# A change to a kernel

A Trainium2 kernel in Tile for eight cores. Each change is traced through the code before it is run; then its result is given, and at the end why.

## The reference

~~~python
import numpy as np
import jax
import jax.numpy as jnp
def _softmax(x, axis=-1):
    return jax.nn.softmax(x, axis=axis)
def _gelu(x):
    return jax.nn.gelu(x, approximate=True)
def _silu(x):
    return jax.nn.silu(x)
def _sigmoid(x):
    return jax.nn.sigmoid(x)
def _layernorm(x, axis=-1, eps=1e-05):
    m = jnp.mean(x, axis=axis, keepdims=True)
    v = jnp.var(x, axis=axis, keepdims=True)
    return (x - m) / jnp.sqrt(v + eps)
def _scatter_add(tgt, idx, src, axis=0):
    return tgt.at[idx].add(src)
def _segment_sum(src, seg, n):
    return jax.ops.segment_sum(src, seg, n)
kernel_name = 'mk_macaron_d1_jaxref_r8_bac1ad'
def setup_float32(seed: int=0):
    np.random.seed(seed)
    _w = jnp.asarray
    def _L0_attn_setup():
        import jax, jax.numpy as jnp
        import numpy as np
        N_HEADS = 16
        EPS = 1e-06
        key = jax.random.key(0)
        ks = jax.random.split(key, 10)
        B, T, D = (2, 256, 128)
        x = jax.random.normal(ks[0], (B, T, D), dtype=jnp.float32)
        norm_w = jnp.ones((D,), dtype=jnp.float32)
        bound = float(np.sqrt(6.0 / (D + D)))
        def lin(k):
            return jax.random.uniform(k, (D, D), dtype=jnp.float32, minval=-bound, maxval=bound)
        Wq, Wk, Wv, Wo = (lin(ks[1]), lin(ks[2]), lin(ks[3]), lin(ks[4]))
        bq = jnp.zeros((D,), dtype=jnp.float32)
        bk = jnp.zeros((D,), dtype=jnp.float32)
        bv = jnp.zeros((D,), dtype=jnp.float32)
        bo = jnp.zeros((D,), dtype=jnp.float32)
        return {'x': x, 'norm_w': norm_w, 'Wq': Wq, 'bq': bq, 'Wk': Wk, 'bk': bk, 'Wv': Wv, 'bv': bv, 'Wo': Wo, 'bo': bo}
    _L0_attn_in = _L0_attn_setup()
    def _L0_ffn_setup():
        import jax, jax.numpy as jnp
        import numpy as np
        D_MODEL = 128
        MLP_DIM = 512
        N_EXPERTS = 8
        B, T = (4, 128)
        key = jax.random.key(0)
        ks = jax.random.split(key, 7)
        scale_in = (1.0 / D_MODEL) ** 0.5
        scale_out = (1.0 / MLP_DIM) ** 0.5
        bound_g = (1.0 / D_MODEL) ** 0.5
        w_gate = jax.random.uniform(ks[0], (D_MODEL, N_EXPERTS), minval=-bound_g, maxval=bound_g, dtype=jnp.float32)
        b_gate = jax.random.uniform(ks[1], (N_EXPERTS,), minval=-bound_g, maxval=bound_g, dtype=jnp.float32)
        W1 = jax.random.uniform(ks[2], (N_EXPERTS, D_MODEL, MLP_DIM), minval=-scale_in, maxval=scale_in, dtype=jnp.float32)
        b1 = jnp.zeros((N_EXPERTS, MLP_DIM), dtype=jnp.float32)
        W2 = jax.random.uniform(ks[3], (N_EXPERTS, MLP_DIM, D_MODEL), minval=-scale_out, maxval=scale_out, dtype=jnp.float32)
        b2 = jnp.zeros((N_EXPERTS, D_MODEL), dtype=jnp.float32)
        x = jax.random.normal(ks[4], (B, T, D_MODEL), dtype=jnp.float32)
        return {'x': x, 'w_gate': w_gate, 'b_gate': b_gate, 'W1': W1, 'b1': b1, 'W2': W2, 'b2': b2}
    _L0_ffn_in = _L0_ffn_setup()
    _d = {'L0_attn_x': _L0_attn_in['x'], 'L0_attn_norm_w': _L0_attn_in['norm_w'], 'L0_attn_Wq': _L0_attn_in['Wq'], 'L0_attn_bq': _L0_attn_in['bq'], 'L0_attn_Wk': _L0_attn_in['Wk'], 'L0_attn_bk': _L0_attn_in['bk'], 'L0_attn_Wv': _L0_attn_in['Wv'], 'L0_attn_bv': _L0_attn_in['bv'], 'L0_attn_Wo': _L0_attn_in['Wo'], 'L0_attn_bo': _L0_attn_in['bo'], 'L0_ffn_w_gate': _L0_ffn_in['w_gate'], 'L0_ffn_b_gate': _L0_ffn_in['b_gate'], 'L0_ffn_W1': _L0_ffn_in['W1'], 'L0_ffn_b1': _L0_ffn_in['b1'], 'L0_ffn_W2': _L0_ffn_in['W2'], 'L0_ffn_b2': _L0_ffn_in['b2']}
    _x0 = _d['L0_attn_x']
    _d['L0_attn_x'] = jax.random.normal(jax.random.fold_in(jax.random.key(0), 1), (8, 256, 128), dtype=_x0.dtype)
    del _x0
    return _d
def reference_float32(L0_attn_x, L0_attn_norm_w, L0_attn_Wq, L0_attn_bq, L0_attn_Wk, L0_attn_bk, L0_attn_Wv, L0_attn_bv, L0_attn_Wo, L0_attn_bo, L0_ffn_w_gate, L0_ffn_b_gate, L0_ffn_W1, L0_ffn_b1, L0_ffn_W2, L0_ffn_b2):
    def _L0_attn_ref(x, norm_w, Wq, bq, Wk, bk, Wv, bv, Wo, bo):
        import jax, jax.numpy as jnp
        import numpy as np
        N_HEADS = 16
        EPS = 1e-06
        B, T, D = x.shape
        H = N_HEADS
        hd = D // H
        xn = x * jax.lax.rsqrt(jnp.mean(x * x, axis=-1, keepdims=True) + EPS) * norm_w
        q = (xn @ Wq.T + bq).reshape(B, T, H, hd).transpose(0, 2, 1, 3)
        k = (xn @ Wk.T + bk).reshape(B, T, H, hd).transpose(0, 2, 1, 3)
        v = (xn @ Wv.T + bv).reshape(B, T, H, hd).transpose(0, 2, 1, 3)
        scale = 1.0 / jnp.sqrt(jnp.asarray(hd, dtype=x.dtype))
        scores = jnp.einsum('bhqd,bhkd->bhqk', q, k) * scale
        causal = jnp.triu(jnp.ones((T, T), dtype=bool), k=1)
        scores = jnp.where(causal, jnp.asarray(-jnp.inf, dtype=scores.dtype), scores)
        attn = jax.nn.softmax(scores, axis=-1)
        out = jnp.einsum('bhqk,bhkd->bhqd', attn, v)
        out = out.transpose(0, 2, 1, 3).reshape(B, T, D)
        out = out @ Wo.T + bo
        return xn + out
    def _L0_ffn_ref(x, w_gate, b_gate, W1, b1, W2, b2):
        import jax, jax.numpy as jnp
        import numpy as np
        D_MODEL = 128
        MLP_DIM = 512
        N_EXPERTS = 8
        B, T = (4, 128)
        b, t, d = x.shape
        x_flat = x.reshape(b * t, d)
        logits = x_flat @ w_gate + b_gate
        probs = jax.nn.softmax(logits, axis=-1)
        route_p = jnp.max(probs, axis=-1)
        route_idx = jnp.argmax(probs, axis=-1)
        h = jnp.einsum('nd,edm->enm', x_flat, W1) + b1[:, None, :]
        h = jax.nn.relu(h)
        y = jnp.einsum('enm,emd->end', h, W2) + b2[:, None, :]
        n = b * t
        out = y[route_idx, jnp.arange(n)] * route_p[:, None]
        return out.reshape(b, t, d)
    x = L0_attn_x
    x = x + 0.5 * _L0_ffn_ref(_layernorm(x, axis=-1), L0_ffn_w_gate, L0_ffn_b_gate, L0_ffn_W1, L0_ffn_b1, L0_ffn_W2, L0_ffn_b2)
    x = x + _L0_attn_ref(_layernorm(x, axis=-1), L0_attn_norm_w, L0_attn_Wq, L0_attn_bq, L0_attn_Wk, L0_attn_bk, L0_attn_Wv, L0_attn_bv, L0_attn_Wo, L0_attn_bo)
    x = x + 0.5 * _L0_ffn_ref(_layernorm(x, axis=-1), L0_ffn_w_gate, L0_ffn_b_gate, L0_ffn_W1, L0_ffn_b1, L0_ffn_W2, L0_ffn_b2)
    return x
_drawn_inputs = setup_float32
def setup_float32(seed=0):
    import zlib
    import numpy as np
    out = dict(_drawn_inputs(seed))
    spreads = {'L0_attn_norm_w': (1.0, 0.2),
     'L0_attn_bq': (0.0, 0.8),
     'L0_attn_bk': (0.0, 0.8),
     'L0_attn_bv': (0.0, 0.1),
     'L0_attn_bo': (0.0, 0.1),
     'L0_ffn_b1': (0.0, 0.8),
     'L0_ffn_b2': (0.0, 0.424)}
    factors = {'L0_ffn_b_gate': 6.653}
    for name, (base, spread) in spreads.items():
        noise = np.random.default_rng([zlib.crc32(name.encode()), seed]).standard_normal(out[name].shape)
        drawn = base * np.exp(spread * noise) if base else spread * noise
        out[name] = jnp.asarray(drawn.astype(out[name].dtype))
    for name, factor in factors.items():
        out[name] = (out[name] * factor).astype(out[name].dtype)
    return out
def setup_inputs():
    return {k: jnp.asarray(v).astype(jnp.bfloat16) for k, v in setup_float32(0).items()}
def reference(**inputs):
    out = reference_float32(**{k: v.astype(jnp.float32) for k, v in inputs.items()})
    return jax.tree.map(lambda v: v.astype(jnp.bfloat16), out)
~~~

## The kernel

This version passes the check below. Lines that stand in the diff are not repeated here, as marked.

~~~python
# ... lines 1 to 26 stand in the diff
            return psA.tile(list(shape), dt, name=name, tag="A")
# ... lines 28 to 280 stand in the diff
        ffn(x2, mine, "b")
        every = const.tile([128, 8, 256], BF16, name="every")
        with tc.collective(replica_groups=[list(range(8))], shared_outs=[every[:]], sems=1) as cc:
# ... lines 284 to 289 stand in the diff
~~~

## The check

Each version is built for the chip and then run in the instruction-level simulator with its race detector on. The run must end, and the outputs must be finite and agree with the reference within bounds. A version can fail by a data race, a semaphore race, a deadlock, NaN or inf, wrong values, a read of memory that it has not written, or a refusal by the build. The simulator fills memory that was never written with NaN and refuses most reads of bytes that still belong to an earlier tile. Tile gives a tile its slot at its first write; tiles of one tag take their slots in the order in which the code first writes them, while other ready work may be reordered; a deadlock over slots is found when the kernel is built.

## Change 1, to the kernel above

~~~diff
--- before.py
+++ after.py
@@ -1,26 +1,25 @@
+from contextlib import ExitStack
 from concourse import mybir, masks
-import concourse.bass as bass
 FP32 = mybir.dt.float32
 BF16 = mybir.dt.bfloat16
-U32 = mybir.dt.uint32
+I32 = mybir.dt.int32
 ALU = mybir.AluOpType
 ACT = mybir.ActivationFunctionType
 AX = mybir.AxisListType
 E = 8
 H = 16
-NEG = -1.0e30
-DVE_EXPERTS = (1, 3, 5, 7)
+DVE_MT = (2, 1, 2, 1, 2, 1, 2, 1)
 def input_shard_spec():
     return {"L0_attn_x": (("core_a", "core_b", "hbm"), None, None)}
 def kernel(tc, ins, outs):
     nc = tc.nc
     out = outs[0]
     x_in = ins["L0_attn_x"]
-    from contextlib import ExitStack
-    with ExitStack() as es:
+    es = ExitStack()
+    with es:
         const = es.enter_context(tc.sbuf_pool(name="const", bufs=1))
-        work = es.enter_context(tc.sbuf_pool(name="work", bufs=2))
-        hpool = es.enter_context(tc.sbuf_pool(name="hp", bufs=3))
+        work = es.enter_context(tc.sbuf_pool(name="work", bufs=1))
+        hpool = es.enter_context(tc.sbuf_pool(name="hp", bufs=4))
         psA = es.enter_context(tc.psum_pool(name="psA", bufs=3))
         psB = es.enter_context(tc.psum_pool(name="psB", bufs=2))
         def A(name, shape=(128, 1024), dt=FP32):
@@ -28,253 +27,244 @@
         def B(name, shape=(128, 512), dt=FP32):
             return psB.tile(list(shape), dt, name=name, tag="B")
         xbf = const.tile([128, 2, 128], BF16, name="xbf")
-        nc.sync.dma_start(out=xbf[:], in_=x_in[0].rearrange("(t p) d -> p t d", p=128))
+        nc.sync.dma_start(out=xbf[:], in_=x_in[0].rearrange("(p t) d -> p t d", t=2))
         wg = const.tile([128, E], BF16, name="wg")
-        nc.sync.dma_start(out=wg[:], in_=ins["L0_ffn_w_gate"][:, :])
+        nc.scalar.dma_start(out=wg[:], in_=ins["L0_ffn_w_gate"][:, :])
         bg = const.tile([1, E], BF16, name="bg")
-        nc.sync.dma_start(out=bg[:], in_=ins["L0_ffn_b_gate"][:].rearrange("(o e) -> o e", o=1))
+        nc.scalar.dma_start(out=bg[:], in_=ins["L0_ffn_b_gate"][:].rearrange("(o e) -> o e", o=1))
         b1r = const.tile([E, 512], BF16, name="b1r")
-        nc.sync.dma_start(out=b1r[:], in_=ins["L0_ffn_b1"][:, :])
+        nc.gpsimd.dma_start(out=b1r[:], in_=ins["L0_ffn_b1"][:, :])
         b2r = const.tile([E, 128], BF16, name="b2r")
-        nc.sync.dma_start(out=b2r[:], in_=ins["L0_ffn_b2"][:, :])
+        nc.gpsimd.dma_start(out=b2r[:], in_=ins["L0_ffn_b2"][:, :])
         W1 = const.tile([128, E, 512], BF16, name="W1")
         W2 = const.tile([128, E, 4, 128], BF16, name="W2")
+        wqkvo = const.tile([128, 4, 128], BF16, name="wqkvo")
+        brow = const.tile([4, 128], BF16, name="brow")
+        nw = const.tile([128, 128], BF16, name="nw")
         for e in range(0, E, 2):
             nc.sync.dma_start(out=W1[:, e:e + 2, :], in_=ins["L0_ffn_W1"][e:e + 2].rearrange("e d m -> d e m"))
-            nc.gpsimd.dma_start(out=W2[:, e:e + 2], in_=ins["L0_ffn_W2"][e:e + 2].rearrange("e (p t) d -> p e t d", t=4))
-        wqkvo = const.tile([128, 4, 128], BF16, name="wqkvo")
+            nc.sync.dma_start(out=W2[:, e:e + 2], in_=ins["L0_ffn_W2"][e:e + 2].rearrange("e (p t) d -> p e t d", t=4))
+        for j, nm in enumerate(("bq", "bk", "bv", "bo")):
+            nc.gpsimd.dma_start(out=brow[j:j + 1, :], in_=ins["L0_attn_" + nm][:].rearrange("(o e) -> o e", o=1))
         for j, nm in enumerate(("Wq", "Wk", "Wv", "Wo")):
-            nc.sync.dma_start(out=wqkvo[:, j, :], in_=ins["L0_attn_" + nm][:, :])
-        brow = const.tile([1, 4, 128], BF16, name="brow")
-        for j, nm in enumerate(("bq", "bk", "bv", "bo")):
-            nc.sync.dma_start(out=brow[:, j, :], in_=ins["L0_attn_" + nm][:].rearrange("(o e) -> o e", o=1))
-        nw = const.tile([128, 128], BF16, name="nw")
-        nc.sync.dma_start(out=nw[:], in_=ins["L0_attn_norm_w"][:].rearrange("(o e) -> o e", o=1).to_broadcast([128, 128]))
+            nc.gpsimd.dma_start(out=wqkvo[:, j, :], in_=ins["L0_attn_" + nm][:, :])
+        nc.gpsimd.dma_start(out=nw[:], in_=ins["L0_attn_norm_w"][:].rearrange("(o e) -> o e", o=1).to_broadcast([128, 128]))
+        mhalf = const.tile([128, 2], FP32, name="mhalf")
+        nc.vector.memset(mhalf[:], -0.5)
         ident = const.tile([128, 128], BF16, name="ident")
-        masks.make_identity(nc, ident[:])
+        nc.gpsimd.memset(ident[:], 0.0)
+        nc.gpsimd.affine_select(out=ident[:], in_=ident[:], compare_op=ALU.not_equal, fill=1.0, base=0,
+                                pattern=[[-1, 128]], channel_multiplier=1)
         identf = const.tile([128, 128], FP32, name="identf")
-        nc.vector.tensor_copy(identf[:], ident[:])
-        ones = const.tile([1, 256], BF16, name="ones")
+        ones = const.tile([1, 128], BF16, name="ones")
         nc.vector.memset(ones[:], 1.0)
+        keep = const.tile([128, 128], BF16, name="keep")
+        nc.gpsimd.memset(keep[:], 1.0)
+        nc.gpsimd.affine_select(out=keep[:], in_=keep[:], compare_op=ALU.is_ge, fill=0.0, base=0,
+                                pattern=[[1, 128]], channel_multiplier=-1)
+        va = const.tile([128, 2, H, 9], BF16, name="va")
+        nc.gpsimd.memset(va[:], 1.0)
+        def rsqrt(var, eps, nm):
+            v = work.tile([128, 2], FP32, name="v" + nm)
+            r = work.tile([128, 2], FP32, name="r" + nm)
+            nc.vector.tensor_scalar(v[:], var, eps[0], eps[1], ALU.mult, ALU.add)
+            nc.gpsimd.tensor_tensor(r[:], v[:], mhalf[:], ALU.pow)
+            return r
+        def layer_stats(x32, eps, nm):
+            st = work.tile([128, 2, 6], FP32, name="st" + nm)
+            mv = work.tile([128, 2, 2], FP32, name="mv" + nm)
+            for t in range(2):
+                nc.vector.bn_stats(out=st[:, t, :], in_=x32[:, t, :])
+            for t in range(2):
+                nc.vector.bn_aggr(out=mv[:, t, :], in_=st[:, t, :])
+            return mv, rsqrt(mv[:, :, 1], eps, nm)
+        def transposed(src, nm, natural=False):
+            pt = B("pt" + nm, (128, 2, 128), BF16)
+            for t in range(2):
+                nc.tensor.transpose(pt[:, t, :], src[:, t, :], ident[:])
+            if natural:
+                xT = work.tile([128, 256], BF16, name="xN" + nm)
+                nc.vector.tensor_copy(xT[:].rearrange("d (p t) -> d t p", t=2), pt[:])
+                return xT
+            xT = work.tile([128, 2, 128], BF16, name="xT" + nm)
+            nc.vector.tensor_copy(xT[:], pt[:])
+            return xT
+        def ffn(x32, dst, nm, setup=None):
+            mv, rs = layer_stats(x32, (1.0, 1e-5), nm)
+            xn32 = work.tile([128, 2, 128], FP32, name="xn32" + nm)
+            hi = work.tile([128, 2, 128], BF16, name="hi" + nm)
+            lo = work.tile([128, 2, 128], BF16, name="lo" + nm)
+            for t in range(2):
+                nc.vector.tensor_scalar(hi[:, t, :], x32[:, t, :], mv[:, t, 0:1], rs[:, t:t + 1], ALU.subtract, ALU.mult)
+            xT = transposed(hi, nm)
+            for t in range(2):
+                nc.vector.tensor_scalar(xn32[:, t, :], x32[:, t, :], mv[:, t, 0:1], rs[:, t:t + 1], ALU.subtract, ALU.mult)
+            nc.gpsimd.tensor_sub(lo[:], xn32[:], hi[:])
+            if setup is not None:
+                b1T, nb1T, corr = setup()
+                ffn.consts = (b1T, nb1T, corr)
+            b1T, nb1T, corr = ffn.consts
+            def routing():
+                lT = transposed(lo, "l" + nm)
+                pg = B("pg" + nm, (128, 2, E))
+                for t in range(2):
+                    nc.tensor.matmul(pg[:, t, :], ones[:], bg[:], start=True, stop=False)
+                    nc.tensor.matmul(pg[:, t, :], xT[:, t, :], wg[:], start=False, stop=False)
+                    nc.tensor.matmul(pg[:, t, :], lT[:, t, :], wg[:], start=False, stop=True)
+                lg = work.tile([128, 2, E], FP32, name="lg" + nm)
+                nc.vector.tensor_copy(lg[:], pg[:])
+                mx = work.tile([128, 2, 8], FP32, name="mx" + nm)
+                ix = work.tile([128, 2, 8], mybir.dt.uint32, name="ix" + nm)
+                for t in range(2):
+                    nc.vector.max(mx[:, t, :], lg[:, t, :])
+                for t in range(2):
+                    nc.vector.max_index(ix[:, t, :], mx[:, t, :], lg[:, t, :])
+                ixf = work.tile([128, 2], FP32, name="ixf" + nm)
+                nc.vector.tensor_copy(ixf[:], ix[:, :, 0])
+                nmx = work.tile([128, 2], FP32, name="nmx" + nm)
+                nc.vector.tensor_scalar_mul(nmx[:], mx[:, :, 0], -1.0)
+                se = work.tile([128, 2], FP32, name="se" + nm)
+                ex = work.tile([128, 2, E], FP32, name="ex" + nm)
+                for t in range(2):
+                    nc.scalar.activation(ex[:, t, :], lg[:, t, :], ACT.Exp, bias=nmx[:, t:t + 1], accum_out=se[:, t:t + 1])
+                hp = work.tile([128, 2], FP32, name="hp" + nm)
+                nc.vector.reciprocal(hp[:], se[:])
+                w = work.tile([128, 2, E], FP32, name="w" + nm)
+                for t in range(2):
+                    nc.vector.tensor_scalar(w[:, t, :], iota8[:], ixf[:, t:t + 1], hp[:, t:t + 1], ALU.is_equal, ALU.mult)
+                po = B("po" + nm, (E, 2, 128))
+                for t in range(2):
+                    nc.tensor.transpose(po[:, t, :], w[:, t, :], identf[:])
+                wT = work.tile([E, 2, 128], FP32, name="wT" + nm)
+                nc.scalar.copy(wT[:], po[:])
+                return w, wT
+            acc = work.tile([128, 2, 128], FP32, name="acc" + nm)
+            hs = [None] * E
+            w = wT = None
+            for s in range(E + 2):
+                if s < E:
+                    e = s
+                    ph = A("ph%d" % e + nm, (128, 4, 256))
+                    for mt in range(4):
+                        nc.tensor.matmul(ph[:, mt, :], W1[:, e, mt::4], xT[:].rearrange("p t c -> p (t c)"), start=True, stop=True)
+                    h = hpool.tile([128, 4, 256], BF16, name="h%d" % e + nm, tag="h")
+                    n = DVE_MT[e]
+                    for mt in range(n, 4):
+                        nc.scalar.activation(h[:, mt, :], ph[:, mt, :], ACT.Relu, bias=b1T[:, e, mt:mt + 1])
+                    nc.vector.tensor_tensor(h[:, 0:n, :], ph[:, 0:n, :], nb1T[:, e, 0:n].unsqueeze(2).to_broadcast([128, n, 256]), ALU.max)
+                    hs[e] = h
+                if s == 1:
+                    w, wT = routing()
+                    pc = B("pcr" + nm, (128, 2, 128))
+                    for t in range(2):
+                        nc.tensor.matmul(pc[:, t, :], wT[:, t, :], corr[:], start=True, stop=True)
+                    nc.vector.tensor_tensor(acc[:], pc[:], x32[:], ALU.add)
+                if s >= 2:
+                    e = s - 2
+                    py = B("py%d" % e + nm, (128, 2, 128))
+                    for t in range(2):
+                        for mt in range(4):
+                            nc.tensor.matmul(py[:, t, :], hs[e][:, mt, t * 128:t * 128 + 128], W2[:, e, mt, :], start=(mt == 0), stop=(mt == 3))
+                    for t in range(2):
+                        o = dst if e == E - 1 else acc
+                        nc.vector.scalar_tensor_tensor(o[:, t, :], py[:, t, :], w[:, t, e:e + 1], acc[:, t, :], ALU.mult, ALU.add)
         iota8 = const.tile([128, E], FP32, name="iota8")
-        nc.gpsimd.iota(iota8[:], pattern=[[1, E]], base=0, channel_multiplier=0, allow_small_or_imprecise_dtypes=True)
-        Cm = const.tile([128, E, 128], BF16, name="Cm")
-        for e in range(E):
-            nc.vector.tensor_scalar(Cm[:, e, :], ident[:], float(e + 1), -1.0, ALU.mult, ALU.add)
-        mq = const.tile([128, 384], BF16, name="mq")
-        mk = const.tile([128, 384], BF16, name="mk")
-        for m, pat, cm in ((mq, -1, 1), (mk, 1, -1)):
-            nc.gpsimd.memset(m[:], 0.0)
-            for c0 in (0, 256):
-                nc.gpsimd.affine_select(out=m[:, c0:c0 + 128], in_=m[:, c0:c0 + 128], compare_op=ALU.is_ge,
-                                        fill=NEG, base=0, pattern=[[pat, 128]], channel_multiplier=cm)
-        WqkT = const.tile([128, 2, H, 32], BF16, name="WqkT")
-        nc.gpsimd.memset(WqkT[:], 0.0)
-        bqk = const.tile([1, 2, H, 32], BF16, name="bqk")
-        nc.gpsimd.memset(bqk[:], 0.0)
-        nc.vector.tensor_copy(bqk[:, :, :, 0:8], brow[:, 0:2, :].rearrange("o j (h d) -> o j h d", d=8))
-        nc.vector.memset(bqk[:, 1, :, 8:9], 1.0)
-        WvoT = const.tile([128, 2, 128], BF16, name="WvoT")
-        pw = B("pw", (128, 4, 128), BF16)
+        def setup_ffn():
+            nc.gpsimd.iota(iota8[:], pattern=[[1, E]], base=0, channel_multiplier=0, allow_small_or_imprecise_dtypes=True)
+            nc.gpsimd.tensor_copy(identf[:], ident[:])
+            pb = A("pb", (128, 4, E), BF16)
+            for mt in range(4):
+                nc.tensor.transpose(pb[:, mt, :], b1r[:, mt::4], ident[0:E, 0:E])
+            b1T = const.tile([128, E, 4], FP32, name="b1T")
+            nc.vector.tensor_copy(b1T[:].rearrange("p e t -> p t e"), pb[:])
+            nb1T = const.tile([128, E, 4], FP32, name="nb1T")
+            nc.vector.tensor_scalar_mul(nb1T[:], b1T[:], -1.0)
+            Z = const.tile([128, E, 2, E], BF16, name="Z")
+            nc.gpsimd.memset(Z[:], 0.0)
+            for e in range(E):
+                nc.gpsimd.tensor_copy(Z[:, e, 0:DVE_MT[e], e], b1T[:, e, 0:DVE_MT[e]])
+            corr = const.tile([E, 128], FP32, name="corr")
+            pc = A("pc", (E, 128))
+            k = [(e, mt) for e in range(E) for mt in range(DVE_MT[e])]
+            for n, (e, mt) in enumerate(k):
+                nc.tensor.matmul(pc[:], Z[:, e, mt, :], W2[:, e, mt, :], start=(n == 0), stop=(n == len(k) - 1))
+            nc.vector.tensor_tensor(corr[:], pc[:], b2r[:], ALU.add)
+            return b1T, nb1T, corr
+        x1 = const.tile([128, 2, 128], FP32, name="x1")
+        ffn(xbf, x1, "a", setup_ffn)
+        pw = A("pw", (128, 4, 128), BF16)
         for j in range(4):
             nc.tensor.transpose(pw[:, j, :], wqkvo[:, j, :], ident[:])
-        nc.vector.tensor_copy(WqkT[:, :, :, 0:8], pw[:, 0:2, :].rearrange("p j (h d) -> p j h d", d=8))
-        nc.vector.tensor_copy(WvoT[:], pw[:, 2:4, :])
-        pb = B("pb", (128, 4, E), BF16)
-        for mt in range(4):
-            nc.tensor.transpose(pb[:, mt, :], b1r[:, mt::4], ident[0:E, 0:E])
-        b1T = const.tile([128, E, 4], FP32, name="b1T")
-        nc.vector.tensor_copy(b1T[:].rearrange("p e t -> p t e"), pb[:])
-        nb1T = const.tile([128, E, 4], FP32, name="nb1T")
-        nc.vector.tensor_scalar_mul(nb1T[:], b1T[:], -1.0)
-        Z = const.tile([128, E, 4, E], BF16, name="Z")
-        for e in range(E):
-            src = nb1T if e in DVE_EXPERTS else b1T
-            nc.vector.tensor_scalar(Z[:, e], src[:, e, :].unsqueeze(2).to_broadcast([128, 4, E]), 0.0, -1.0, ALU.max, ALU.mult)
-            if e in DVE_EXPERTS:
-                nc.vector.tensor_copy(Z[:, e, :, e], b1T[:, e, :])
-            else:
-                nc.vector.memset(Z[:, e, :, e], 0.0)
-        corr = const.tile([E, 128], FP32, name="corr")
-        pc = B("pc", (E, 128))
-        for e in range(E):
-            for mt in range(4):
-                nc.tensor.matmul(pc[:], Z[:, e, mt, :], W2[:, e, mt, :], start=(e == 0 and mt == 0), stop=(e == E - 1 and mt == 3))
-        nc.vector.tensor_tensor(corr[:], pc[:], b2r[:], ALU.add)
-        def layer_stats(x32, scale, eps, nm):
-            st = work.tile([128, 2, 6], FP32, name="st" + nm)
-            mv = work.tile([128, 2, 2], FP32, name="mv" + nm)
-            for t in range(2):
-                nc.vector.bn_stats(out=st[:, t, :], in_=x32[:, t, :])
-                nc.vector.bn_aggr(out=mv[:, t, :], in_=st[:, t, :])
-            rs = work.tile([128, 2], FP32, name="rs" + nm)
-            epst = const.tile([128, 1], FP32, name="eps" + nm)
-            nc.gpsimd.memset(epst[:], eps)
-            nc.scalar.activation(rs[:], mv[:, :, 1], ACT.Ln, bias=epst[:], scale=scale)
-            nc.scalar.activation(rs[:], rs[:], ACT.Exp, scale=-0.5)
-            return mv, rs
-        def ffn(x32, dst, nm):
-            mv, rs = layer_stats(x32, 1.0, 1e-5, nm)
-            xn32 = work.tile([128, 2, 128], FP32, name="xn32" + nm)
-            hl = work.tile([128, 2, 2, 128], BF16, name="hl" + nm)
-            for t in range(2):
-                nc.vector.tensor_scalar(xn32[:, t, :], x32[:, t, :], mv[:, t, 0:1], rs[:, t:t + 1], ALU.subtract, ALU.mult)
-            nc.vector.tensor_copy(hl[:, 0], xn32[:])
-            nc.vector.tensor_sub(hl[:, 1], xn32[:], hl[:, 0])
-            pt = B("pt" + nm, (128, 2, 2, 128), BF16)
-            for j in range(2):
-                for t in range(2):
-                    nc.tensor.transpose(pt[:, j, t, :], hl[:, j, t, :], ident[:])
-            xT = work.tile([128, 2, 2, 128], BF16, name="xT" + nm)
-            nc.vector.tensor_copy(xT[:], pt[:])
-            pg = B("pg" + nm, (128, 2, E))
-            for t in range(2):
-                nc.tensor.matmul(pg[:, t, :], ones[:, 0:128], bg[:], start=True, stop=False)
-                nc.tensor.matmul(pg[:, t, :], xT[:, 0, t, :], wg[:], start=False, stop=False)
-                nc.tensor.matmul(pg[:, t, :], xT[:, 1, t, :], wg[:], start=False, stop=True)
-            lg = work.tile([128, 2, E], FP32, name="lg" + nm)
-            nc.vector.tensor_copy(lg[:], pg[:])
-            mx = work.tile([128, 2, 8], FP32, name="mx" + nm)
-            ix = work.tile([128, 2, 8], U32, name="ix" + nm)
-            D = work.tile([128, 2, E, 128], BF16, name="D" + nm)
-            oh = work.tile([128, 2, E], FP32, name="oh" + nm)
-            ixf = work.tile([128, 2], FP32, name="ixf" + nm)
-            for t in range(2):
-                nc.vector.max(mx[:, t, :], lg[:, t, :])
-                nc.vector.max_index(ix[:, t, :], mx[:, t, :], lg[:, t, :])
-            nc.vector.tensor_copy(ixf[:], ix[:, :, 0])
-            for t in range(2):
-                nc.vector.tensor_scalar(D[:, t], Cm[:], ixf[:, t:t + 1], None, ALU.is_equal)
-            pxm = []
-            xm = work.tile([128, E, 2, 128], BF16, name="xm" + nm)
-            for half in range(2):
-                p = A("pxm%d" % half + nm, (128, 4, 2, 128))
-                p = p[:].rearrange("p a b c -> p (a b c)").rearrange("p (t e c) -> p t e c", t=2, e=4)
-                for t in range(2):
-                    nc.tensor.matmul(p[:, t], hl[:, 0, t, :], D[:, t, half * 4:half * 4 + 4, :], start=True, stop=True)
-                    o = xm[:, half * 4:half * 4 + 4, t, :]
-                    if t == 0:
-                        nc.vector.tensor_copy(o, p[:, t])
-                    else:
-                        nc.scalar.copy(o, p[:, t])
-            for t in range(2):
-                nc.vector.tensor_scalar(oh[:, t, :], iota8[:], ixf[:, t:t + 1], None, ALU.is_equal)
-            nmx = work.tile([128, 2], FP32, name="nmx" + nm)
-            nc.vector.tensor_scalar_mul(nmx[:], mx[:, :, 0], -1.0)
-            se = work.tile([128, 2], FP32, name="se" + nm)
-            ex = work.tile([128, E], FP32, name="ex" + nm)
-            for t in range(2):
-                nc.scalar.activation(ex[:], lg[:, t, :], ACT.Exp, bias=nmx[:, t:t + 1], accum_out=se[:, t:t + 1])
-            hp = work.tile([128, 2], FP32, name="hp" + nm)
-            nc.vector.reciprocal(hp[:], se[:])
-            nc.vector.tensor_scalar_mul(hp[:], hp[:], 0.5)
-            po = B("po" + nm, (E, 2, 128))
-            for t in range(2):
-                nc.tensor.transpose(po[:, t, :], oh[:, t, :], identf[:])
-            ohT = work.tile([E, 2, 128], FP32, name="ohT" + nm)
-            nc.scalar.copy(ohT[:], po[:])
-            py = B("py" + nm, (128, 2, 128))
-            for t in range(2):
-                nc.tensor.matmul(py[:, t, :], ohT[:, t, :], corr[:], start=(t == 0), stop=False, skip_group_check=True)
-            for e in range(E):
-                ph = A("ph%d" % e + nm, (128, 4, 256))
-                for mt in range(4):
-                    nc.tensor.matmul(ph[:, mt, :], W1[:, e, mt::4], xm[:, e].rearrange("p t c -> p (t c)"), start=True, stop=True)
-                h = hpool.tile([128, 4, 256], BF16, name="h", tag="h")
-                if e in DVE_EXPERTS:
-                    nc.vector.tensor_tensor(h[:], ph[:], nb1T[:, e, :].unsqueeze(2).to_broadcast([128, 4, 256]), ALU.max)
-                else:
-                    for mt in range(4):
-                        nc.scalar.activation(h[:, mt, :], ph[:, mt, :], ACT.Relu, bias=b1T[:, e, mt:mt + 1])
-                for mt in range(4):
-                    for t in range(2):
-                        nc.tensor.matmul(py[:, t, :], h[:, mt, t * 128:t * 128 + 128], W2[:, e, mt, :], start=False,
-                                         stop=(e == E - 1 and mt == 3), skip_group_check=True)
-            for t in range(2):
-                nc.vector.scalar_tensor_tensor(dst[:, t, :], py[:, t, :], hp[:, t:t + 1], x32[:, t, :], ALU.mult, ALU.add)
-        x1 = const.tile([128, 2, 128], FP32, name="x1")
-        ffn(xbf, x1, "a")
-        mv, rs = layer_stats(x1, 1.0 + 1e-6, 1e-11, "m")
+        WT = const.tile([128, 4, 128], BF16, name="WT")
+        nc.vector.tensor_copy(WT[:], pw[:])
+        pbr = A("pbr", (128, 4), BF16)
+        nc.tensor.transpose(pbr[:], brow[:], ident[0:4, 0:4])
+        bcol = const.tile([128, 4], FP32, name="bcol")
+        nc.vector.tensor_copy(bcol[:], pbr[:])
+        bcolb = const.tile([128, 4], BF16, name="bcolb")
+        nc.vector.tensor_copy(bcolb[:], pbr[:])
+        pbo = A("pbo", (1, 128))
+        nc.tensor.matmul(pbo[:], bcolb[:, 2:3], WT[:, 3, :], start=True, stop=False)
+        nc.tensor.matmul(pbo[:], bcolb[:, 3:4], ident[:], start=False, stop=True)
+        bo = const.tile([1, 2, 128], BF16, name="bo")
+        nc.vector.tensor_copy(bo[:, 0, :], pbo[:])
+        nc.vector.tensor_tensor(bo[:, 1, :], pbo[:], bo[:, 0, :], ALU.subtract)
+        jm = const.tile([128, 4], FP32, name="jm")
+        nc.vector.tensor_reduce(jm[:], ident[:].rearrange("p (i j d) -> p j i d", i=4, j=4), AX.XY, ALU.add)
+        mv, rs = layer_stats(x1, (1.0 + 1e-6, 1e-11), "m")
         xa32 = work.tile([128, 2, 128], FP32, name="xa32")
+        xc = work.tile([128, 2, 128], FP32, name="xc")
         xab = work.tile([128, 2, 128], BF16, name="xab")
         for t in range(2):
-            nc.vector.tensor_scalar(xa32[:, t, :], x1[:, t, :], mv[:, t, 0:1], rs[:, t:t + 1], ALU.subtract, ALU.mult)
-        nc.vector.tensor_tensor(xa32[:], xa32[:], nw[:].unsqueeze(1).to_broadcast([128, 2, 128]), ALU.mult)
-        nc.vector.tensor_copy(xab[:], xa32[:])
+            nc.vector.tensor_scalar(xc[:, t, :], x1[:, t, :], mv[:, t, 0:1], rs[:, t:t + 1], ALU.subtract, ALU.mult)
+            nc.vector.tensor_tensor(xab[:, t, :], xc[:, t, :], nw[:], ALU.mult)
+        nat = transposed(xab, "xa", natural=True)
         res = work.tile([128, 2, 128], FP32, name="res")
+        for t in range(2):
+            nc.gpsimd.tensor_tensor(xa32[:, t, :], xc[:, t, :], nw[:], ALU.mult)
         nc.gpsimd.tensor_add(res[:], x1[:], xa32[:])
-        pt = B("pxaT", (128, 2, 128), BF16)
-        for t in range(2):
-            nc.tensor.transpose(pt[:, t, :], xab[:, t, :], ident[:])
-        xaT = work.tile([128, 256], BF16, name="xaT")
-        nc.vector.tensor_copy(xaT[:], pt[:].rearrange("p t c -> p (t c)"))
-        qT = const.tile([128, 4, 256], BF16, name="qT")
-        kT = const.tile([128, 4, 256], BF16, name="kT")
-        qa = const.tile([128, 4, 256], BF16, name="qa")
-        for j, dstT in ((1, kT), (0, qT)):
-            pq = A("pqk%d" % j, (128, 4, 256))
-            for g in range(4):
-                nc.tensor.matmul(pq[:, g, :], bqk[:, j, 4 * g:4 * g + 4, :].rearrange("o h c -> o (h c)"), ones[:], start=True, stop=False)
-                nc.tensor.matmul(pq[:, g, :], WqkT[:, j, 4 * g:4 * g + 4, :].rearrange("p h c -> p (h c)"), xaT[:], start=False, stop=True)
-            if j == 0:
-                nc.scalar.mul(dstT[:], pq[:], 8.0 ** -0.5)
-            else:
-                nc.vector.tensor_copy(dstT[:], pq[:])
-        va = const.tile([128, 2, H, 9], BF16, name="va")
-        nc.gpsimd.memset(va[:], 1.0)
+        qT = const.tile([128, 256], BF16, name="qT")
+        kT = const.tile([128, 256], BF16, name="kT")
+        kz = const.tile([128, 4, 256], BF16, name="kz")
+        pk = B("pk", (128, 2, 256))
+        nc.tensor.matmul(pk[:, 1, :], WT[:, 1, :], nat[:], start=True, stop=True)
+        nc.tensor.matmul(pk[:, 0, :], WT[:, 0, :], nat[:], start=True, stop=True)
+        nc.vector.tensor_scalar(kT[:], pk[:, 1, :], bcol[:, 1:2], None, ALU.add)
+        nc.vector.tensor_scalar(qT[:], pk[:, 0, :], bcol[:, 0:1], 8.0 ** -0.5, ALU.add, ALU.mult)
+        for j in range(4):
+            nc.vector.tensor_scalar(kz[:, j, :], kT[:], jm[:, j:j + 1], None, ALU.mult)
         pv = B("pv", (128, 2, 128))
-        for t in range(2):
-            nc.tensor.matmul(pv[:, t, :], ones[:, 0:128], brow[:, 2, :], start=True, stop=False)
-            nc.tensor.matmul(pv[:, t, :], xaT[:, t * 128:t * 128 + 128], WvoT[:, 0, :], start=False, stop=True)
-        for t in range(2):
-            nc.vector.tensor_copy(va[:, t, :, 0:8], pv[:, t, :].rearrange("p (h d) -> p h d", d=8))
-        M = const.tile([128, 2, 4, 4, 32], BF16, name="M")
-        nc.gpsimd.memset(M[:], 0.0)
+        for kt in range(2):
+            nc.tensor.matmul(pv[:, kt, :], nat[:, 128 * kt:128 * kt + 128], WT[:, 2, :], start=True, stop=True)
+        nc.vector.tensor_copy(va[:, :, :, 0:8], pv[:].rearrange("p t (h d) -> p t h d", d=8))
         po = B("pO", (128, 2, H, 9))
-        for g in range(4):
+        for j in range(4):
             for pr in range(2):
-                s = A("s%d%d" % (g, pr), (128, 2, 512))
+                s = A("st%d%d" % (j, pr), (128, 2, 512))
                 for ii in range(2):
-                    i = 2 * pr + ii
-                    r = slice(32 * i, 32 * i + 32)
-                    nc.tensor.matmul(s[:, ii, 0:384], ident[:], mq[:], start=True, stop=False)
-                    nc.tensor.matmul(s[:, ii, 0:128], qT[r, g, 0:128], kT[r, g, 0:128], start=False, stop=False)
-                    nc.tensor.matmul(s[:, ii, 128:384], qT[r, g, 128:256], kT[r, g, 0:256], start=False, stop=True)
-                nc.vector.tensor_reduce(M[:, 0, g, 2 * pr:2 * pr + 2, 8], s[:, :, 0:128], AX.X, ALU.max, negate=True)
-                nc.vector.tensor_reduce(M[:, 1, g, 2 * pr:2 * pr + 2, 8], s[:, :, 128:384], AX.X, ALU.max, negate=True)
-            pm = A("pm%d" % g, (128, 256))
-            for t in range(2):
-                nc.tensor.matmul(pm[:, t * 128:t * 128 + 128], M[:, t, g].rearrange("p i c -> p (i c)"), ident[:], start=True, stop=True)
-            nc.vector.tensor_tensor(qa[:, g, :], pm[:, 0:256], qT[:, g, :], ALU.add)
-            for pr in range(2):
-                s = A("st%d%d" % (g, pr), (128, 2, 512))
+                    r = slice(32 * (2 * pr + ii), 32 * (2 * pr + ii) + 32)
+                    nc.tensor.matmul(s[:, ii, 0:256], kz[r, j, 0:128], qT[r, 0:256], start=True, stop=True)
+                    nc.tensor.matmul(s[:, ii, 256:384], kz[r, j, 128:256], qT[r, 128:256], start=True, stop=True)
+                P = hpool.tile([128, 2, 3, 128], BF16, name="P%d%d" % (j, pr), tag="P")
+                nc.scalar.activation(P[:].rearrange("p a b c -> p a (b c)"), s[:, :, 0:384], ACT.Exp)
+                nc.vector.tensor_tensor(P[:, :, 0:3:2, :], P[:, :, 0:3:2, :], keep[:].unsqueeze(1).unsqueeze(1).to_broadcast([128, 2, 2, 128]), ALU.mult)
                 for ii in range(2):
-                    i = 2 * pr + ii
-                    r = slice(32 * i, 32 * i + 32)
-                    nc.tensor.matmul(s[:, ii, 0:384], ident[:], mk[:], start=True, stop=False)
-                    nc.tensor.matmul(s[:, ii, 0:256], kT[r, g, 0:128], qa[r, g, 0:256], start=False, stop=False)
-                    nc.tensor.matmul(s[:, ii, 256:384], kT[r, g, 128:256], qa[r, g, 128:256], start=False, stop=True)
-                P = hpool.tile([128, 2, 384], BF16, name="P", tag="P")
-                nc.scalar.activation(P[:], s[:, :, 0:384], ACT.Exp)
-                for ii in range(2):
-                    h = 4 * g + 2 * pr + ii
-                    nc.tensor.matmul(po[:, 0, h, :], P[:, ii, 0:128], va[:, 0, h, :], start=True, stop=True)
-                    nc.tensor.matmul(po[:, 1, h, :], P[:, ii, 128:256], va[:, 0, h, :], start=True, stop=False)
-                    nc.tensor.matmul(po[:, 1, h, :], P[:, ii, 256:384], va[:, 1, h, :], start=False, stop=True)
+                    h = 4 * (2 * pr + ii) + j
+                    nc.tensor.matmul(po[:, 0, h, :], P[:, ii, 0, :], va[:, 0, h, :], start=True, stop=True)
+                    nc.tensor.matmul(po[:, 1, h, :], P[:, ii, 1, :], va[:, 0, h, :], start=True, stop=False)
+                    nc.tensor.matmul(po[:, 1, h, :], P[:, ii, 2, :], va[:, 1, h, :], start=False, stop=True)
         rec = work.tile([128, 2, H], FP32, name="rec")
         nc.vector.reciprocal(rec[:], po[:, :, :, 8])
         ob = work.tile([128, 2, H, 8], BF16, name="ob")
         for t in range(2):
             nc.vector.tensor_tensor(ob[:, t], po[:, t, :, 0:8], rec[:, t, :].unsqueeze(2).to_broadcast([128, H, 8]), ALU.mult)
-        pt = B("poT", (128, 2, 128), BF16)
-        for t in range(2):
-            nc.tensor.transpose(pt[:, t, :], ob[:, t].rearrange("p h d -> p (h d)"), ident[:])
-        oT = work.tile([128, 2, 128], BF16, name="oT")
-        nc.vector.tensor_copy(oT[:], pt[:])
+        oT = transposed(ob[:].rearrange("p t h d -> p t (h d)"), "o")
         pp = B("pp", (128, 2, 128))
-        for t in range(2):
-            nc.tensor.matmul(pp[:, t, :], ones[:, 0:128], brow[:, 3, :], start=True, stop=False)
-            nc.tensor.matmul(pp[:, t, :], oT[:, t, :], WvoT[:, 1, :], start=False, stop=True)
+        onat = oT[:].rearrange("d q p -> d (q p)")
+        for t in range(2):
+            nc.tensor.matmul(pp[:, t, :], ones[:], bo[:, 0, :], start=True, stop=False)
+            nc.tensor.matmul(pp[:, t, :], ones[:], bo[:, 1, :], start=False, stop=False)
+            nc.tensor.matmul(pp[:, t, :], onat[:, t::2], WT[:, 3, :], start=False, stop=True)
         x2 = const.tile([128, 2, 128], FP32, name="x2")
         nc.vector.tensor_tensor(x2[:], pp[:], res[:], ALU.add)
         mine = const.tile([128, 2, 128], BF16, name="mine")
@@ -284,6 +274,5 @@
             (recv,) = cc.sems
             cc.remote_dma_broadcast_einops(every[:], mine[:].rearrange("p t d -> p (t d)"), remote_sem=recv, repeat="R p f -> S p R f")
             cc.wait_inc(recv, 16, acquire=[every[:]])
-        for r in range(8):
-            nc.sync.dma_start(out=out[r].rearrange("(t p) d -> p t d", p=128),
-                              in_=every[:, r, :].rearrange("p (t d) -> p t d", t=2))
+        for k, eng in ((0, nc.sync), (4, nc.scalar)):
+            eng.dma_start(out=out[k:k + 4].rearrange("r (p t) d -> p r (t d)", t=2), in_=every[:, k:k + 4, :])
~~~

### Trace

1. Hunks in order.
 - Header: `DVE_MT` replaces `DVE_EXPERTS`. `work` goes to `bufs=1` and `hp` to `bufs=4`. `psA` and `psB` stay.
 - Loads: x is viewed as `"(p t) d -> p t d"`, DMAs move between queues, and `brow` becomes [4,128].
 - Constants: `mhalf`, a hand-built `ident`, `keep`, and an early `va` memset.
 - Helpers: `rsqrt` by pow, `layer_stats`, and `transposed` with a natural order.
 - `ffn`: all experts run on all tokens. `routing()` builds `w` and `wT`, and the sums go into SBUF `acc`.
 - `setup_ffn`: `Z` is [128,E,2,E], and `corr` is a matmul chain in tag A.
 - Attention: `WT`, `bcol`, folded `bo`, head mask `jm`, `kz`, no max subtraction, and a multiplicative `keep`.
 - Tail: two output DMAs of four ranks each.

2. PSUM space. Tag A's largest tile is [128,1024] FP32, two banks, times 3 gives 6. Tag B takes one bank each, times 2, giving 2. `pk` (128,2,256) FP32 is 2048 B, exactly a bank; `pO` is 288 × 4 = 1152 B; `s` is 4096 B. The total is eight banks, which is all there are.

3. Does the new token order survive attention? Tile slot (p,t) now holds token 2p+t. `xT[:].rearrange("d (p t) -> d t p", t=2)` receives `pt`, so `nat` column 2p+t is token 2p+t. Queries and keys are then in natural order. At the end `onat[:, t::2]` takes tokens t, t+2, ..., which matches `res[:, t, :]`. The output view `"r (p t) d -> p r (t d)"` inverts the load.

4. Does `kz` pick the right head? `jm` sums `ident` over i and d in "p (i j d)", so jm[p,j] is 1 when (p//8)%4 = j. Rows 32i..32i+31 of `kz[:, j]` keep only features of head 4i+j. The store index is `h = 4 * (2 * pr + ii) + j`. First trip j=0, pr=0, ii=0: head 0, rows 0-31. Middle j=1, pr=1, ii=0: rows 64-71 masked for j=1 are 72-79, head 9, and 4·2+1 = 9. Last: 4·3+3 = 15.

5. Could two row tiles meet in one PSUM bank? `s[:, ii, ...]` gives each ii its own 512-word bank, and each ii has one row tile. Both matmuls in that bank come from the same row tile. The PSUM page of the Trainium skill warns that a `first_mm` clears bits for the whole bank; both are single matmuls with `start=True, stop=True` on disjoint columns, so no partial sum is lost.

6. Causal mask: `keep` has pattern +1 and multiplier -1 with `is_ge`, so it is 1 where q ≥ k. `P[:, :, 0:3:2, :]` selects (k0,q0) and (k1,q1), the diagonal blocks. Block 1 is (k0,q1) and needs no mask. Unshifted scores have spread near 1.6, so `Exp` in FP32 does not overflow. Column 8 of `va` stays 1 and gives the sum.

7. Biases: `bcolb[:, 2:3]` against `WT[:, 3, :]` gives bv·Wo^T, valid since the attention rows sum to one; `bcolb[:, 3:4]` against `ident` adds bo. `bo[:, 0]` and `bo[:, 1]` are its high and low parts, and both matmuls with `ones` precede the projection. Each DVE operation here has one PSUM input.

8. Normalisation: `v = var*eps[0] + eps[1]`, then `ALU.pow` with -0.5, both operands in SBUF, so GpSimd touches no PSUM. The Trainium skill does not say whether pow is carried by that engine's tensor_tensor; nothing printed speaks against it.

9. Does any slot order block? `hs[s]` lives from s to s+2, so three live against four slots; h4 at s=4 needs h0, read at s=2. In tag B the order is pt, ptl, pg, po, pcr, py0, ..., each evacuated soon after it is written. `pb` and `pc` of setup are evacuated from tag A before ph0. `work` names carry `nm`, so one slot each suffices. No cycle appears.

10. Is `ph` read by two engines in one bank? With `DVE_MT[e]` = 1, ScalarE reads mt=1 and VectorE reads mt=0, both in bank 0. Tile serialises two engines on one bank of a tensor, so this is slow rather than a collision.

11. The bias trick: VectorE yields max(z,-b1) = relu(z+b1) - b1 for mt < n. `Z[:, e, 0:DVE_MT[e], e]` holds b1 for exactly those mt, and k enumerates the same pairs, 12 in all. `corr` row e is b1·W2 + b2. Weighted by `wT`, it restores what was subtracted. `iota8`, `identf` and `corr` are all written by `setup()` before `routing()` at s=1.

12. Does the residual sum carry the reference's factor? The reference has `x = x + 0.5 * _L0_ffn_ref(...)`. The removed code had `nc.vector.tensor_scalar_mul(hp[:], hp[:], 0.5)` after the reciprocal. The new code has only `nc.vector.reciprocal(hp[:], se[:])`, then `w = (iota8 == ixf) * hp`. `se` is the sum of exp(logit - max), so hp is the route probability itself. For a token with se = 2.5, w at its expert is 0.4, where 0.2 is needed.

13. Is the half placed elsewhere? `W2` and `b2r` are loaded unscaled; `corr` is `pc + b2r`; `acc` is `pc + x32`; the final line is `py * w + acc`. `h` is plain relu. The only printed halves are `mhalf`, used in pow, and attention's 8^-0.5. None reaches the FFN term, so each FFN contribution is doubled, in both calls.

14. Size of the error: y has spread about 0.6 with the random b2, and route probability about 0.35, so the extra 0.5·p·y is about 0.1 per element in `x1`. `x2` adds the normalised x1, and the second FFN adds another 0.1. Against outputs of spread near 2 this is several percent, far beyond bfloat16 rounding.

15. Weighing: the layout, masks, banks and slots close on their lines. The lost 0.5 is certain on every schedule and produces finite numbers. The pow on GpSimd is a lesser doubt about the build. The forecast is a completed run with wrong values.

Verdict before the run: it gives wrong values (chance of passing: 5 in 100).

### Result

The version gave wrong values.

~~~text
AssertionError: relative error 1.182515e-01 > 2e-2
assert 0.11825147732182857 < 0.02
~~~

## Trying a fix

Steps 12 and 13 found this fault: `hp` is the bare reciprocal of `se`, and no other line halves the FFN term. The reported relative error 1.182515e-01 against 2e-2 fits the several percent or more of step 14. A repair must scale `hp` by 0.5 before `w` is built, so that the expert sums and `corr` are both halved.

~~~diff
--- before.py
+++ after.py
@@ -130,4 +130,5 @@
                 hp = work.tile([128, 2], FP32, name="hp" + nm)
                 nc.vector.reciprocal(hp[:], se[:])
+                nc.vector.tensor_scalar_mul(hp[:], hp[:], 0.5)
                 w = work.tile([128, 2, E], FP32, name="w" + nm)
                 for t in range(2):
~~~

`w` takes `hp` as its factor, and `wT` is its transpose, so one multiplication halves both the `py` sums and the `corr` term while `x32` enters `acc` unscaled. Both calls of `ffn` share the line. No tile or bank is added, and the in-place update is ordered by its data dependence. The remaining risk is a smaller numerical fault that the doubled term hid, such as bfloat16 scores or a differing expert choice. Chance of passing: 91 in 100.

The patched version passed the check.

The run confirms that the halved `hp` restores agreement within the bound; it was not run on a chip. The patch cures the fault and adds one VectorE operation to each call of `ffn`. The half could equally be applied to `w` before its transpose, so "must scale `hp`" above is stricter than the fault requires. Two more wordings need correction: step 14 says "several percent", not "several percent or more", and for "bfloat16 scores", the scores stand in the FP32 tile `s`, with BF16 operands.

## Why change 1 failed

The reference code decides the case: it adds `0.5 * _L0_ffn_ref(...)`, so every part of that term, b2 and the b1 correction included, needs the half exactly once. Before the change, the multiply by 0.5 after the reciprocal supplied it for both `ffn` calls. A chip would be harmed too, since the same instructions compute the same doubled term (not run).

The trace in hindsight. The forecast before the first run was right, by the right cause; steps 12 and 13 decided it. Step 4 is false in "rows 64-71 masked for j=1 are 72-79": at pr=1, ii=0 the slice is rows 64-95, of which 72-79 stay; its head 9 is right. Step 13's "`h` is plain relu" is false for the blocks that VectorE writes, which hold relu less b1 as step 11 says; no half enters there either. Step 9's "`work` names carry `nm`" is not true of `xa32`, `xc`, `xab`, `res`, `rec` and `ob`; each of these is made only once, so one slot still suffices. Step 14 says "several percent"; the message gives 11.8 percent, and that step rested on a guessed probability and spread. The pass settles step 8's doubt about `ALU.pow` for the build and the simulator, not for a chip; the same line stands in the patched version.

To carry over. When a rewrite drops a scaling instruction, follow the constant from the reference through every factor of the new product, here among them `py`, `se`, `hp`, `w`, `wT` and `corr`, until the line that now carries it is found, or found to be missing.
